# A change to a kernel

A Trainium2 kernel in raw Bass. Each change is traced through the code before it is run; then its result is given, and at the end why.

## The inputs

The reference program's inputs, by name, type and shape:

~~~text
x: float32 [16, 256, 256]
ctx_1024: float32 [16, 120, 256]
L0_attn_qkv_w: float32 [256, 768]
L0_attn_qkv_b: float32 [768]
L0_attn_gate_w: float32 [256, 256]
L0_attn_gate_b: float32 [256]
L0_attn_ln_g: float32 [256]
L0_attn_ln_b: float32 [256]
L0_xattn_Wq: float32 [256, 256]
L0_xattn_bq: float32 [256]
L0_xattn_Wk: float32 [256, 256]
L0_xattn_bk: float32 [256]
L0_xattn_Wv: float32 [256, 256]
L0_xattn_bv: float32 [256]
L0_xattn_Wo: float32 [256, 256]
L0_xattn_bo: float32 [256]
L0_ffn_gate_w: float32 [8, 256]
L0_ffn_w1: float32 [8, 256, 256]
L0_ffn_w2: float32 [8, 256, 256]
L0_ffn_w3: float32 [8, 256, 256]
L0_ffn_w1s: float32 [1, 256, 256]
L0_ffn_w2s: float32 [1, 256, 256]
L0_ffn_w3s: float32 [1, 256, 256]
~~~

## The kernel

This version passes the check below. Parts that the changes do not touch are left out, as marked.

~~~python
from contextlib import ExitStack
import concourse.bass as bass
from concourse import mybir
P = 128
ALU = mybir.AluOpType
ACT = mybir.ActivationFunctionType
AX = mybir.AxisListType
F32 = mybir.dt.float32
BF16 = mybir.dt.bfloat16
I32 = mybir.dt.int32
U32 = mybir.dt.uint32
LN_EPS = 1e-5
DEN_EPS = 1e-6
TOP_K = 2
# ... lines 15 to 38 left out
):
    B, T, D = x.shape
    S = ctx_mem.shape[1]
    E = w13.shape[0]
    HEADS = 16
    HD = D // HEADS
    KC = D // P
    TT = T // P
    NT = B * TT
    HC = P // HD
    QH = HC // 2
    UNITS = TT * KC * 2
# ... lines 51 to 60 stand in the diff
        def sem(name):
            return ctx.enter_context(nc.semaphore(name))
        banks = [ctx.enter_context(nc.psum_tensor(f"bank{i}", [P, 512], F32)) for i in range(8)]
        A, BB, C, DD, EE, FF, GG, HH = banks
        def half(bank):
            return bank[:].rearrange("p (a n) -> p a n", a=2)
# ... lines 67 to 70 left out
        wv_sb = sb("wv_sb", [P, KC, D])
# ... lines 72 to 77 stand in the diff
        bv_row = sb("bv_row", [P, D])
# ... lines 79 to 82 left out
        before = sb("before", [P, P], BF16)
        ones_b = sb("ones_b", [P, P], BF16)
        head_mask = sb("head_mask", [P, HC])
# ... lines 86 to 96 stand in the diff
        rstd1 = sb("rstd1", [P, TT])
        z1 = sb("z1", [P, TT, D])
        xn_t = sb("xn_t", [P, KC, T])
        th = sb("th", [P, KC, T])
        gate = sb("gate", [P, KC, T])
        kg = sb("kg", [P, KC, T])
        kg1 = sb("kg1", [P, KC, T])
        ek = sb("ek", [P, KC, T])
        eq = sb("eq", [P, KC, T])
        q1 = sb("q1", [P, KC, T])
        q_t, k_t = q1, kg1
# ... lines 108 to 114 left out
        k_blk = sb("k_blk", [P, KC, HC, S])
# ... lines 116 to 120 left out
        z2 = sb("z2", [P, TT, D])
        z2_t = sb("z2_t", [P, KC, T])
        q2_t = sb("q2_t", [P, KC, T])
        mx = sb("mx", [P, 2, QH])
# ... lines 125 to 132 stand in the diff
        var3 = sb("var3", [P, TT])
        rstd3 = sb("rstd3", [P, TT])
        z3 = sb("z3", [P, TT, D])
# ... lines 136 to 144 left out
        score = sb("score", [P, TT, TOP_K])
        pick = sb("pick", [P, TT, TOP_K, E])
        pick_b = sb("pick_b", [P, TT, E], BF16)
# ... lines 148 to 155 stand in the diff
        cnt = sb("cnt", [P, E])
        tiles_i = sb("tiles_i", [P, E], I32)
        tiles = sb("tiles", [P, E])
        tile_end = sb("tile_end", [P, E])
        coef = sb("coef", [P, E])
        iota_t = sb("iota_t", [1, EXPERT_TILES])
        tile_e = sb("tile_e", [1, EXPERT_TILES])
# ... lines 163 to 185 stand in the diff
            sem(n) for n in ("stats1_s", "mv1_s", "var1_s", "rstd1_s", "z1_s", "z1t_p", "xnt_s"))
        gate_p, k_p, q_p, v_p, sc_p, av_p = (sem(n) for n in ("gate_p", "k_p", "q_p", "v_p", "sc_p", "av_p"))
        th_s, gate_s, kg_s, kg1_s, ek_s, q1_s, qt_s, kt_s, v_s, at_s, den_s, rden_s, x2_s = (
            sem(n) for n in ("th_s", "gate_s", "kg_s", "kg1_s", "ek_s", "q1_s", "qt_s", "kt_s", "v_s", "at_s", "den_s",
                             "rden_s", "x2_s"))
        ctxt_p, k2_p, v2_p, z2t_p, q2_p, s_p, pt_p, o_p, den2_p, y_p = (
# ... lines 192 to 195 left out
        max_s, sub_s, exp_s, pt_s, rec_s, ot_s, xb_s, x3_s = (
            sem(n) for n in ("max_s", "sub_s", "exp_s", "pt_s", "rec_s", "ot_s", "xb_s", "x3_s"))
        stats3_s, mv3_s, var3_s, rstd3_s, z3_s, z3t_p, x3t_s, lgt_p, lgt_s, lg_p, lg_s = (
            sem(n) for n in ("stats3_s", "mv3_s", "var3_s", "rstd3_s", "z3_s", "z3t_p", "x3t_s", "lgt_p", "lgt_s",
                             "lg_p", "lg_s"))
        top_s, topi_s, topf_s, diff_s, ediff_s, esum_s, erec_s, score_s, pick_s, pickb_s, rank_p = (
            sem(n) for n in ("top_s", "topi_s", "topf_s", "diff_s", "ediff_s", "esum_s", "erec_s", "score_s", "pick_s",
                             "pickb_s", "rank_p"))
        posx_s, base_s, posm_s, posf_s, pos_s, xs_s, scattered = (
# ... lines 205 to 221 stand in the diff
        vectors = (ln_g, ln_b, b_qkv[0:D], b_qkv[D:2 * D], b_gate, bq, bk)
# ... lines 223 to 226 left out
        def after(eng, s, count):
            if not isinstance(count, int) or count > 0:
                eng.wait_ge(s, count)
        def apart(eng):
            eng.nop(nofuse=True)
        @block.sync
        def _(sp):
            sp.dma_start(x_all[:, 0:TT, :], x_v[0]).then_inc(x_in, 16)
# ... lines 235 to 267 stand in the diff
                with nc.allow_non_contiguous_dma(reason="channels onto partitions, once"):
                    act.dma_start(cols[:, i, :], v.rearrange("(c p) -> p c", p=P)).then_inc(cols_in, 16)
# ... lines 270 to 275 stand in the diff
                act.wait_ge(z1t_p, b + 1)
# ... lines 277 to 316 left out
            def q2_scale(b):
                act.wait_ge(q2_p, b + 1)
                after(act, s_p, UNITS * b)
                for c in range(KC):
                    i = act.activation(q2_t[:, c, :], half(DD)[:, c, :], ACT.Identity, bias=cols2[:, 2, c:c + 1],
                                       scale=SCALE)
# ... lines 323 to 326 left out
            def p_copy(b, u):
                j, h0 = (u // 2) % 2, (u // 4) * HC + (u % 2) * QH
                act.wait_ge(pt_p, UNITS * b + u + 1)
                if u == 0:
                    after(act, o_p, b)
                bank = (GG, HH)[u % 2]
                act.copy(p_t[:, h0:h0 + QH, j * P:(j + 1) * P],
# ... lines 334 to 352 stand in the diff
                for u in range(UNITS + 1):
                    if has2 and u < UNITS:
                        soft_exp(j, u)
                    if has1 and u == 0:
                        gate_tanh(i)
                    if has1 and u == 1:
                        k2_bias(i)
                    if has1 and u == 3:
                        q_exp(i)
                    if has3 and u == 5:
                        x3_copy(l)
                    if has2 and 1 <= u < UNITS:
                        p_copy(j, u - 1)
                    if has1 and u == 1:
                        k_exp(i)
                    if more1 and u == 6:
                        norm_t(i + 1)
                if has1:
                    z2_copy(i)
                if has3:
# ... lines 373 to 393 stand in the diff
                after(act, eu_s, n - 1)
                act.activation(eth[:, s, :], (C, DD)[s][:, 0:D], ACT.Tanh, scale=0.5).then_inc(eth_s, 1)
            def tile_copy_h(n, s):
                act.wait_ge(eht_p, n + 1)
# ... lines 398 to 408 stand in the diff
            tile_step(0, 0)
            tile_step(1, 1)
            with act.Fori(1, EXPERT_TILES // 2 - 1) as m:
                n = 2 * m
                tile_step(n, 0)
# ... lines 414 to 426 stand in the diff
            g.memset(ident[:], 1.0)
# ... lines 428 to 430 left out
            g.memset(head_mask[:], 1.0)
# ... lines 432 to 438 stand in the diff
            g.iota(iota_t[:], [[1, EXPERT_TILES]], base=0, channel_multiplier=0,
# ... lines 440 to 445 stand in the diff
                g.affine_select(out=causal3[:, d], in_=causal3[:, d], compare_op=ALU.is_ge, fill=0.0, base=0,
                                pattern=[[1, P]], channel_multiplier=-1)
# ... lines 448 to 451 left out
            g.affine_select(out=head_mask[:], in_=head_mask[:], compare_op=ALU.is_ge, fill=0.0, base=0,
                            pattern=[[-HD, HC]], channel_multiplier=1).then_inc(zeroed, 1)
            pool.wait_ge(zeroed, 2)
# ... lines 455 to 461 stand in the diff
            g.tensor_scalar(cols2[:, 1, :], cols[:, BG, :], 0.5, None, ALU.mult).then_inc(cols_ready, 1)
            g.tensor_scalar(cols2[:, 2, :], cols[:, BQ2, :], SCALE, None, ALU.mult).then_inc(cols_ready, 1)
            def rstd(b, mv, mv_s, var, var_s, out_, out_s, twice, readers):
                pool.wait_ge(mv_s, b + 1)
                apart(pool)
                scale, offset = (1.0 + LN_EPS, LN_EPS * LN_EPS) if twice else (1.0, LN_EPS)
# ... lines 468 to 471 left out
            def k_blocks(b, c):
                pool.wait_ge(k2_s, b + 1)
                after(pool, s_p, UNITS * b - UNITS // KC * (KC - 1 - c))
                g.tensor_tensor(k_blk[:, c], k2[:, c:c + 1, :].to_broadcast([P, HC, S]),
                                head_mask[:].rearrange("p (h a) -> p h a", a=1).to_broadcast([P, HC, S]),
                                ALU.mult).then_inc(kblk_s, 1)
            def residual_bias(b):
                pool.wait_ge(x2_s, b + 1)
                pool.wait_ge(z2_s, b + 1)
                x2 = x_all[:, bass.ds(b * TT, TT), :]
# ... lines 482 to 488 stand in the diff
                for j in range(TT):
                    for k in range(TOP_K):
# ... lines 491 to 497 stand in the diff
                if has2:
                    residual_bias(j)
                if has3:
                    rstd(l, mv3, mv3_s, var3, var3_s, rstd3, rstd3_s, False, z3_s)
                if has1:
                    k_blocks(i, 0)
# ... lines 504 to 554 stand in the diff
                for m in range(KC):
# ... lines 556 to 559 left out
            def project_rows(bank, src, w, c0):
                for j in range(TT):
                    for c in range(KC):
                        i = pe.matmul(half(bank)[:, j, :], src[:, c, j * P:(j + 1) * P], w[:, c, c0:c0 + D],
                                      start=(c == 0), stop=(c == KC - 1))
                return i
# ... lines 566 to 600 left out
            def values(b):
# ... lines 602 to 607 stand in the diff
                pe.matmul(A[:, 0:D + 1], at[:, 2, :], v_ext[:, 1, :], start=False, stop=True).then_inc(av_p, 1)
# ... lines 609 to 627 left out
            def q2_proj(b):
                pe.wait_ge(z2t_s, b + 1)
                pe.wait_ge(x2_s, b + 1)
                project(DD, wq_sb, 0, z2_t).then_inc(q2_p, 1)
            def head_scores(b, u):
                c, j, h0 = u // 4, (u // 2) % 2, (u % 2) * QH
                if u == 0:
                    pe.wait_ge(q2t_s, b + 1)
# ... lines 636 to 641 stand in the diff
                pe.wait_ge(exp_s, UNITS * b + u + 1)
                after(pe, pt_s, UNITS * b + u - 1)
                bank = (GG, HH)[u % 2]
# ... lines 645 to 647 left out
            def head_values(b):
                pe.wait_ge(vpad_s, b + 1)
# ... lines 650 to 655 stand in the diff
                    for c in range(KC):
# ... lines 657 to 663 left out
            def out_proj(b):
                pe.wait_ge(ot_s, b + 1)
                project_rows(C, o_t, wo_sb, 0).then_inc(y_p, 1)
            def z3_turn(b):
                pe.wait_ge(z3_s, b + 1)
                turn_tiles(C, z3).then_inc(z3t_p, 1)
# ... lines 670 to 676 stand in the diff
                pe.wait_ge(lgt_s, b + 1)
                apart(pe)
# ... lines 679 to 681 left out
            def ranks(b):
                pe.wait_ge(pickb_s, b + 1)
                pe.wait_ge(lg_s, b + 1)
                pe.matmul(C[:, 0:E], before[:], pick_b[:, 0, :], start=True, stop=True)
                pe.matmul(C[:, E:2 * E], before[:], pick_b[:, 1, :], start=True, stop=False)
# ... lines 687 to 693 stand in the diff
                if has1:
                    ctx_turn(i)
                if has3:
                    head_values(l)
                for u in range(UNITS + 1):
                    if has2 and u < UNITS:
                        head_scores(j, u)
                    if has1 and u == 0:
                        gate_proj(i)
                    if has1 and u == 1:
                        k2_proj(i)
                    if has3 and u == 5:
                        z3_turn(l)
                    if has1 and u == 3:
                        q_proj(i)
                    if has2 and 1 <= u < UNITS:
                        p_turn(j, u - 1)
                    if has1 and u == 1:
                        k_proj(i)
                    if has3 and u == 2:
# ... lines 714 to 719 stand in the diff
                        values(i)
                    if has3 and u == 6:
                        logits_t(l)
                    if more1 and u == 6:
                        z1_turn(i + 1)
                if has3:
                    logits(l)
                if has1:
# ... lines 728 to 752 stand in the diff
                for c in range(KC):
                    i = pe.transpose((A, BB)[s][:, c * P:(c + 1) * P], xe[:, s, c * P:(c + 1) * P], ident[:])
                i.then_inc(xet_p, 1)
            def tile_up(n, s):
                e = nc.tensor.value_load(tab_e[0:1, bass.ds(n, 1)], min_val=0, max_val=E - 1)
                pe.wait_ge(xet_s, n + 1)
                after(pe, eh_s, n - 1)
                for c in range(KC):
                    i = pe.matmul((C, DD)[s][:], xe_t[:, s, c, :], w13_sb[:, bass.ds(e, 1), c, :].squeeze(1),
                                  start=(c == 0), stop=(c == KC - 1))
                i.then_inc(h_p, 1)
            def tile_turn_h(n, s):
# ... lines 765 to 768 left out
                i.then_inc(eht_p, 1)
            def tile_down(n, s):
                e = nc.tensor.value_load(tab_e[0:1, bass.ds(n, 1)], min_val=0, max_val=E - 1)
                pe.wait_ge(eht_s, n + 1)
                after(pe, ey_s, n - 1)
                for c in range(KC):
# ... lines 775 to 791 stand in the diff
                tile_step(n, 0)
# ... lines 793 to 817 stand in the diff
                after(dve, readers, b)
                apart(dve)
# ... lines 820 to 900 left out
            def soft_shift(b, u):
                bank = (EE, FF)[u % 2][:, 0:QH * S].rearrange("p (h s) -> p h s", h=QH)
# ... lines 903 to 970 left out
            def place(b):
                dve.wait_ge(rank_p, b + 1)
                dve.tensor_tensor(posx[:], C[:, 0:TT * E].rearrange("p (j e) -> p j e", j=TT),
                                  base[:].rearrange("p (a e) -> p a e", a=1).to_broadcast([P, TT, E]),
                                  ALU.add).then_inc(posx_s, 1)
                dve.wait_ge(posx_s, b + 1)
                dve.tensor_tensor(base[:], C[:, 2 * E:3 * E], base[:], ALU.add).then_inc(base_s, 1)
                for k in range(TOP_K):
# ... lines 979 to 991 stand in the diff
                if has2:
                    v_place(j)
                for u in range(UNITS):
                    if has2:
                        soft_shift(j, u)
                    if more1 and u == 0:
                        moments1(i + 1)
                    if has1 and u == 1:
                        k_gated(i)
                        k_plus(i)
                    if has3 and u == 2:
                        residual2(l)
                        moments3(l)
                    if u == 3:
                        if more1:
                            norm1(i + 1)
                        if has1:
                            q_elu(i)
                            k_elu(i)
                        if has3:
                            norm3(l)
                        if has1:
# ... lines 1014 to 1019 stand in the diff
                    if has3 and u == 6:
                        logits_copy(l)
                    if has1 and u == 6:
                        norm2(i)
# ... lines 1024 to 1043 stand in the diff
            dve.wait_ge(tab_step, 1)
            dve.tensor_scalar(tiles_i[:], cnt[:], 1.0 / P, 0.5 - 0.5 / P, ALU.mult, ALU.add).then_inc(tab_step, 1)
# ... lines 1046 to 1064 left out
            dve.tensor_reduce(tile_r[:], past_c, AX.X, ALU.add).then_inc(tab_step, 1)
            dve.tensor_scalar(tab_e[:], tile_e[:], float(E - 1), None, ALU.min).then_inc(tab_step, 1)
            dve.wait_ge(tab_step, t0 + 5)
            dve.scalar_tensor_tensor(out=tile_r[:], in0=iota_t[:], scalar=float(P), in1=tile_r[:], op0=ALU.mult,
# ... lines 1069 to 1089 stand in the diff
                dve.scalar_tensor_tensor(out=eu[:, s, :], in0=eth[:, s, :], scalar=1.0, in1=bank[:, 0:D], op0=ALU.add,
                                         op1=ALU.mult).then_inc(eu_s, 1)
                dve.wait_ge(eu_s, n + 1)
                after(dve, eht_p, n - 1)
                dve.scalar_tensor_tensor(out=eh[:, s, :], in0=eu[:, s, :], scalar=0.5, in1=bank[:, D:2 * D],
# ... lines 1095 to 1132 stand in the diff
    from concourse import mybir as _mybir
# ... lines 1134 to 1163 left out
~~~

## The check

Each version is built for the chip and then run in the instruction-level simulator with its race detector on. The run must end, and the outputs must be finite and agree with the reference within bounds. A version can fail by a data race, a semaphore race, a deadlock, NaN or inf, wrong values, a read of memory that it has not written, or a refusal by the build. The simulator fills memory that was never written with NaN and refuses most reads of bytes that still belong to an earlier tile.

## Change 1, to the kernel above

~~~diff
--- before.py
+++ after.py
@@ -51,10 +51,12 @@
     SCALE = float(HD) ** -0.5
     REGION = B * T + P
     IDLE_ROW = E * REGION
+    ROW = D + 1
+    SPARE_ROW = B * T * TOP_K
     EXPERT_TILES = TOP_K * NT + E
     PR = 4
-    rows_in = nc.dram_tensor("rows_in", (IDLE_ROW + P, D), F32, kind="Internal").ap()
-    rows_out = nc.dram_tensor("rows_out", (EXPERT_TILES * P, D), F32, kind="Internal").ap()
+    rows_in = nc.dram_tensor("rows_in", (IDLE_ROW + P, ROW), F32, kind="Internal").ap()
+    rows_out = nc.dram_tensor("rows_out", (SPARE_ROW + P, D), F32, kind="Internal").ap()
     with ExitStack() as ctx:
         def sb(name, shape, dt=F32):
             return ctx.enter_context(nc.sbuf_tensor(name, shape, dt))
@@ -72,6 +74,9 @@
         wo_sb = sb("wo_sb", [P, KC, D])
         router_sb = sb("router_sb", [P, KC, E])
         w13_sb = sb("w13_sb", [P, E, KC, 2 * D])
+        w2_sb = sb("w2_sb", [P, E, KC, D])
+        w13s_sb = sb("w13s_sb", [P, KC, 2 * D])
+        w2s_sb = sb("w2s_sb", [P, KC, D])
         cols = sb("cols", [P, 8, KC])
         G_, B_, BQ, BK, BG, BQ2, BK2 = range(7)
         cols2 = sb("cols2", [P, 4, KC])
@@ -86,11 +91,8 @@
         pair_ones = sb("pair_ones", [S, 2, 2 * HD])
         minus_half = sb("minus_half", [P, TT])
         iota_e = sb("iota_e", [P, E])
-        zeros = sb("zeros", [P, D])
+        pad_rows = sb("pad_rows", [P, ROW])
         x_all = sb("x_all", [P, NT, D])
-        x3n_t = sb("x3n_t", [P, KC, B * T])
-        pos_f = sb("pos_f", [P, NT, TOP_K])
-        pos_all = sb("pos_all", [P, NT, TOP_K], I32)
         stats1 = sb("stats1", [P, TT, 6])
         mv1 = sb("mv1", [P, TT, 2])
         var1 = sb("var1", [P, TT])
@@ -125,8 +127,6 @@
         pr = sb("pr", [P, PR, QH, S])
         p_full = sb("p_full", [P, HEADS, T])
         p_t = p_full[0:S]
-        assert E * KC * D <= HEADS * T
-        w2_sb = p_full[:].rearrange("p h t -> p (h t)")[:, 0:E * KC * D].rearrange("p (e c n) -> p e c n", e=E, c=KC)
         o_t = sb("o_t", [P, KC, T])
         stats3 = sb("stats3", [P, TT, 6])
         mv3 = sb("mv3", [P, TT, 2])
@@ -148,8 +148,13 @@
         base = sb("base", [P, E])
         posx = sb("posx", [P, TT, E])
         posm = sb("posm", [P, TT, TOP_K, E])
+        pos_f = sb("pos_f", [P, TT, TOP_K])
         pos_cur = sb("pos_cur", [P, TT, TOP_K], I32)
-        xs = sb("xs", [P, TT, TOP_K, D])
+        xs = sb("xs", [P, TT, TOP_K, ROW])
+        dest = sb("dest", [P, TT, TOP_K])
+        x3n_t = sb("x3n_t", [P, KC, T])
+        sth = sb("sth", [P, KC, T])
+        sh = sb("sh", [P, KC, T])
         iota_p = sb("iota_p", [P, 1])
         ebase = sb("ebase", [P, E])
         pad_i = sb("pad_i", [P, E], I32)
@@ -163,23 +168,20 @@
         tile_r = sb("tile_r", [1, EXPERT_TILES])
         tab_e = sb("tab_e", [1, EXPERT_TILES], I32)
         tab_r = sb("tab_r", [1, EXPERT_TILES], I32)
-        assert EXPERT_TILES * E <= 2 * KC * T and KC * 3 * D <= KC * HC * S
+        assert 2 * EXPERT_TILES * E <= PR * QH * S
         pr_flat = pr[:].rearrange("p a h s -> p (a h s)")
         past, past_c = (pr_flat[0:1, k * EXPERT_TILES * E:(k + 1) * EXPERT_TILES * E]
                         .rearrange("p (n e) -> p n e", e=E) for k in range(2))
-        assert NT * TOP_K * (E - 1) <= KC * T and 2 * EXPERT_TILES * E + NT * TOP_K <= PR * QH * S
-        beyond, beyond_c = (t[:].rearrange("p c t -> p (c t)")[:, 0:NT * TOP_K * (E - 1)]
-                            .rearrange("p (n e) -> p n e", e=E - 1) for t in (ek, q1))
-        moved = pr_flat[:, 2 * EXPERT_TILES * E:2 * EXPERT_TILES * E + NT * TOP_K]
-        k_blk_flat = k_blk[:].rearrange("p c h s -> p (c h s)")
-        w13s_sb = k_blk_flat[:, 0:KC * 2 * D].rearrange("p (c n) -> p c n", c=KC)
-        w2s_sb = k_blk_flat[:, KC * 2 * D:KC * 3 * D].rearrange("p (c n) -> p c n", c=KC)
-        xe, xe_t, eth, eu, eh, eh_t, ey = (t[:] for t in (z1, xn_t, th, gate, kg, kg1, ek))
+        xe = sb("xe", [P, 2, ROW])
+        dest_all = sb("dest_all", [P, EXPERT_TILES])
+        dest_i = sb("dest_i", [P, 2], I32)
+        xe_t, eth, eu, eh, eh_t, ey = (t[:] for t in (xn_t, th, gate, kg, kg1, ek))
         xe_t = xe_t.rearrange("p s (c t) -> p s c t", c=KC)
         eh_t = eh_t.rearrange("p s (c t) -> p s c t", c=KC)
-        sth, su, sh, sum1, sum2, fin = (t[:] for t in (eq, q1, q_t, k_t, z2, z3))
-        got = xs[:].rearrange("p j k d -> p (j k) d")
-        pos_now = sb("pos_now", [P, TT, TOP_K], I32)
+        GOT = 4
+        assert B % GOT == 0 and GOT * TT * TOP_K * D <= HEADS * T
+        got = p_full[:].rearrange("p h t -> p (h t)")[:, 0:GOT * TT * TOP_K * D].rearrange(
+            "p (g j k d) -> p g j k d", g=GOT, j=TT, k=TOP_K)
         x_in, ctx_in, w_in, cols_in, exp_w_in = (sem(n) for n in ("x_in", "ctx_in", "w_in", "cols_in", "exp_w_in"))
         cols_ready, const, zeroed = sem("cols_ready"), sem("const"), sem("zeroed")
         stats1_s, mv1_s, var1_s, rstd1_s, z1_s, z1t_p, xnt_s = (
@@ -205,17 +207,20 @@
             sem(n) for n in ("posx_s", "base_s", "posm_s", "posf_s", "pos_s", "xs_s", "scattered"))
         base0_s, vones_s, padi_s, padded, idle_in, tab_step, tab_s = (
             sem(n) for n in ("base0_s", "vones_s", "padi_s", "padded", "idle_in", "tab_step", "tab_s"))
-        moved_s = sem("moved_s")
         shared_in, w2_in = sem("shared_in"), sem("w2_in")
         xe_in = [sem("xe_in0"), sem("xe_in1")]
-        xet_p, xet_s, h_p, eth_s, eu_s, eh_s, eht_p, eht_s, ey_p, ey_s, ey_out = (
+        ey_out = [sem("ey_out0"), sem("ey_out1")]
+        xet_p, xet_s, h_p, eth_s, eu_s, eh_s, eht_p, eht_s, ey_p, ey_s, dest_s = (
             sem(n) for n in ("xet_p", "xet_s", "h_p", "eth_s", "eu_s", "eh_s", "eht_p", "eht_s", "ey_p", "ey_s",
-                             "ey_out"))
-        a_p, b_p, sth_s, su_s, sh_s, sy_p, posn_s, got_s, sum1_s, sum2_s, fin_s, fin_out = (
-            sem(n) for n in ("a_p", "b_p", "sth_s", "su_s", "sh_s", "sy_p", "posn_s", "got_s", "sum1_s", "sum2_s",
-                             "fin_s", "fin_out"))
+                             "dest_s"))
+        a_p, b_p, sth_s, su_s, sh_s, sy_p, x4_s = (
+            sem(n) for n in ("a_p", "b_p", "sth_s", "su_s", "sh_s", "sy_p", "x4_s"))
+        xdest_s, dstep_s, sum1_s, fin_s, fin_out, dest0_s = (
+            sem(n) for n in ("xdest_s", "dstep_s", "sum1_s", "fin_s", "fin_out", "dest0_s"))
+        got_in = [sem(f"got_in{k}") for k in range(GOT)]
         x_v = x.rearrange("b (j p) d -> b p j d", p=P)
         out_v = out.rearrange("b (j p) d -> b p j d", p=P)
+        got_v = rows_out[0:SPARE_ROW, :].rearrange("(b j p k) d -> b p j k d", j=TT, p=P, k=TOP_K)
         weights = ((wg_sb, w_gate), (wqkv_sb, w_qkv), (wk_sb, wk_t), (wv_sb, wv_t), (wq_sb, wq_t), (wo_sb, wo_t),
                    (router_sb, router_t))
         shared_weights = ((w13s_sb, w13s), (w2s_sb, w2s))
@@ -235,33 +240,36 @@
             sp.dma_start(ctx_sb[:], ctx_mem[0]).then_inc(ctx_in, 16)
             for dst, src in weights:
                 sp.dma_start(dst[:], src.rearrange("(c p) n -> p c n", p=P)).then_inc(w_in, 16)
+            for dst, src in shared_weights:
+                sp.dma_start(dst[:], src.rearrange("(c p) n -> p c n", p=P)).then_inc(shared_in, 16)
             with sp.Fori(1, B) as b:
                 sp.wait_ge(x_in, 16 * b)
                 sp.dma_start(x_all[:, bass.ds(b * TT, TT), :], x_v[bass.ds(b, 1)].squeeze(0)).then_inc(x_in, 16)
                 sp.wait_ge(ctxt_p, b)
                 sp.dma_start(ctx_sb[:], ctx_mem[bass.ds(b, 1)].squeeze(0)).then_inc(ctx_in, 16)
-            sp.wait_ge(o_p, B)
-            sp.dma_start(w2_sb, w2.rearrange("e (c p) n -> p e c n", p=P)).then_inc(w2_in, 16)
-            sp.wait_ge(s_p, UNITS * B)
-            for dst, src in shared_weights:
-                sp.dma_start(dst, src.rearrange("(c p) n -> p c n", p=P)).then_inc(shared_in, 16)
             sp.wait_ge(scattered, 16 * B * TT * TOP_K)
             sp.wait_ge(padded, 16 * E)
             sp.wait_ge(idle_in, 16)
             sp.wait_ge(tab_s, 1)
             def load_tile(n, s):
                 row = nc.sync.value_load(tab_r[0:1, bass.ds(n, 1)], min_val=0, max_val=IDLE_ROW)
-                after(sp, xet_p, n - 1)
+                after(sp, xet_s, n - 1)
                 sp.dma_start(xe[:, s, :], rows_in[bass.ds(row, P), :]).then_inc(xe_in[s], 16)
             load_tile(0, 0)
             load_tile(1, 1)
             with sp.Fori(1, EXPERT_TILES // 2) as m:
                 load_tile(2 * m, 0)
                 load_tile(2 * m + 1, 1)
-            with sp.Fori(0, B) as b:
-                sp.wait_ge(fin_s, b + 1)
-                sp.dma_start(out_v[bass.ds(b, 1)].squeeze(0), fin).then_inc(fin_out, 16)
-            sp.wait_ge(fin_out, 16 * B)
+            sp.wait_ge(ey_out[0], 8 * EXPERT_TILES)
+            sp.wait_ge(ey_out[1], 8 * EXPERT_TILES)
+            def load_got(b, k):
+                after(sp, fin_s, b - GOT + 1)
+                sp.dma_start(got[:, k], got_v[bass.ds(b, 1)].squeeze(0)).then_inc(got_in[k], 16)
+            for b in range(GOT):
+                load_got(b, b)
+            with sp.Fori(1, B // GOT) as m:
+                for k in range(GOT):
+                    load_got(GOT * m + k, k)
         @block.scalar
         def _(act):
             for i, v in enumerate(vectors):
@@ -270,6 +278,7 @@
             for dst, v in rows:
                 act.dma_start(dst[:], v.rearrange("(a d) -> a d", a=1).to_broadcast([P, D])).then_inc(cols_in, 16)
             act.dma_start(w13_sb[:], w13.rearrange("e (c p) n -> p e c n", p=P)).then_inc(exp_w_in, 16)
+            act.dma_start(w2_sb[:], w2.rearrange("e (c p) n -> p e c n", p=P)).then_inc(exp_w_in, 16)
             act.wait_ge(cols_in, N_COLS)
             act.wait_ge(cols_ready, 4)
             def norm_t(b):
@@ -334,19 +343,24 @@
                          bank[0:S, :].rearrange("s (h t) -> s h t", h=QH)).then_inc(pt_s, 1)
             def x3_copy(b):
                 act.wait_ge(z3t_p, b + 1)
-                act.copy(x3n_t[:, :, bass.ds(b * T, T)], half(C)).then_inc(x3t_s, 1)
+                after(act, b_p, b)
+                act.copy(x3n_t[:], half(C)).then_inc(x3t_s, 1)
             def scale_rows(b):
                 act.wait_ge(score_s, b + 1)
                 after(act, scattered, 16 * TT * TOP_K * b)
                 for j in range(TT):
                     for k in range(TOP_K):
-                        i = act.activation(xs[:, j, k, :], z3[:, j, :], ACT.Copy, scale=score[:, j, k:k + 1])
+                        i = act.activation(xs[:, j, k, 0:D], z3[:, j, :], ACT.Copy, scale=score[:, j, k:k + 1])
                 i.then_inc(xs_s, 1)
+            def shared_tanh(b):
+                act.wait_ge(a_p, b + 1)
+                after(act, sh_s, b)
+                act.activation(sth[:], half(EE), ACT.Tanh, scale=0.5).then_inc(sth_s, 1)
             def router_exp(b):
                 act.wait_ge(diff_s, b + 1)
                 after(act, score_s, b)
                 act.activation(ediff[:], diff[:], ACT.Exp).then_inc(ediff_s, 1)
-            def turn(i, has1, has2, has3, more1):
+            def turn(i, has1, has2, has3, more1, has4=True):
                 j, l = i - 1, i - 2
                 if has1:
                     ctx_copy(i)
@@ -373,21 +387,25 @@
                     router_exp(l)
                 if has2:
                     p_copy(j, UNITS - 1)
+                if has3:
+                    shared_tanh(l)
                 if has1:
                     q2_scale(i)
                 if has3:
                     scale_rows(l)
             norm_t(0)
-            for i in range(3):
-                turn(i, True, i >= 1, i >= 2, True)
-            with act.Fori(3, B - 1) as i:
+            for i in range(4):
+                turn(i, True, i >= 1, i >= 2, True, i >= 3)
+            with act.Fori(4, B - 1) as i:
                 turn(i, True, True, True, True)
             turn(B - 1, True, True, True, False)
             turn(B, False, True, True, False)
             turn(B + 1, False, False, True, False)
+            turn(B + 2, False, False, False, False)
             def tile_copy_x(n, s):
                 act.wait_ge(xet_p, n + 1)
                 after(act, h_p, n - 1)
+                act.copy(dest_all[:, bass.ds(n, 1)], xe[:, s, D:D + 1])
                 act.copy(xe_t[:, s], (A, BB)[s][:, 0:D].rearrange("p (c t) -> p c t", c=KC)).then_inc(xet_s, 1)
             def tile_tanh(n, s):
                 act.wait_ge(h_p, n + 1)
@@ -398,11 +416,11 @@
                 after(act, ey_p, n - 1)
                 act.copy(eh_t[:, s], (EE, FF)[s][:, 0:D].rearrange("p (c t) -> p c t", c=KC)).then_inc(eht_s, 1)
             def tile_step(n, s, ahead2=True, ahead1=True):
+                if ahead1:
+                    tile_tanh(n + 1, 1 - s)
                 if ahead2:
                     tile_copy_x(n + 2, s)
                 tile_copy_h(n, s)
-                if ahead1:
-                    tile_tanh(n + 1, 1 - s)
             tile_copy_x(0, 0)
             tile_copy_x(1, 1)
             tile_tanh(0, 0)
@@ -414,13 +432,10 @@
                 tile_step(n + 1, 1)
             tile_step(EXPERT_TILES - 2, 0, ahead2=False)
             tile_step(EXPERT_TILES - 1, 1, ahead2=False, ahead1=False)
-            def shared_tanh(b):
-                act.wait_ge(a_p, b + 1)
-                after(act, su_s, b)
-                act.activation(sth, half(A), ACT.Tanh, scale=0.5).then_inc(sth_s, 1)
-            shared_tanh(0)
-            with act.Fori(1, B) as b:
-                shared_tanh(b)
+            with act.Fori(0, B) as b:
+                act.wait_ge(fin_s, b + 1)
+                act.dma_start(out_v[bass.ds(b, 1)].squeeze(0), x_all[:, bass.ds(b * TT, TT), :]).then_inc(fin_out, 16)
+            act.wait_ge(fin_out, 16 * B)
         @block.gpsimd
         def _(pool):
             g = nc.gpsimd
@@ -432,7 +447,9 @@
             g.memset(pair_ones[:], 0.0)
             g.memset(minus_half[:], -0.5)
             g.memset(v_pad[:], 0.0)
-            g.memset(zeros[:], 0.0)
+            g.memset(pad_rows[:], 0.0)
+            g.iota(dest[:], [[P * TOP_K, TT], [1, TOP_K]], base=0, channel_multiplier=TOP_K,
+                   allow_small_or_imprecise_dtypes=True)
             g.iota(iota_e[:], [[1, E]], base=0, channel_multiplier=0, allow_small_or_imprecise_dtypes=True)
             g.iota(ebase[:], [[REGION, E]], base=0, channel_multiplier=0, allow_small_or_imprecise_dtypes=True)
             g.iota(iota_p[:], [[0, 1]], base=0, channel_multiplier=1, allow_small_or_imprecise_dtypes=True)
@@ -440,6 +457,8 @@
                    allow_small_or_imprecise_dtypes=True)
             g.memset(v_ext[:, :, D:D + 1], 1.0).then_inc(zeroed, 1)
             pool.wait_ge(zeroed, 1)
+            g.iota(pad_rows[:, D:ROW], [[0, 1]], base=SPARE_ROW, channel_multiplier=1,
+                   allow_small_or_imprecise_dtypes=True)
             g.affine_select(out=ident[:], in_=ident[:], compare_op=ALU.is_equal, fill=0.0, base=0,
                             pattern=[[-1, P]], channel_multiplier=1)
             for d in (0, 2):
@@ -455,7 +474,7 @@
             g.affine_select(out=head_mask[:], in_=head_mask[:], compare_op=ALU.is_ge, fill=0.0, base=HD - 1,
                             pattern=[[HD, HC]], channel_multiplier=-1).then_inc(const, 1)
             pool.wait_ge(const, 1)
-            g.dma_start(rows_in[IDLE_ROW:IDLE_ROW + P, :], zeros[:]).then_inc(idle_in, 16)
+            g.dma_start(rows_in[IDLE_ROW:IDLE_ROW + P, :], pad_rows[:]).then_inc(idle_in, 16)
             pool.wait_ge(cols_in, N_COLS)
             g.memset(cols2[:, 3, :], 0.5).then_inc(cols_ready, 1)
             g.tensor_scalar(cols2[:, 0, :], cols[:, BQ, :], 1.0, None, ALU.add).then_inc(cols_ready, 1)
@@ -482,7 +501,16 @@
                 g.tensor_tensor(x2, x2,
                                 bo_row[:].rearrange("p (a d) -> p a d", a=1).to_broadcast([P, TT, D]),
                                 ALU.add).then_inc(xb_s, 1)
+            def mark_rows(b):
+                after(pool, scattered, 16 * TT * TOP_K * b)
+                after(pool, dstep_s, b)
+                apart(pool)
+                g.tensor_copy(xs[:, :, :, D:ROW].squeeze(3), dest[:]).then_inc(xdest_s, 1)
+                pool.wait_ge(xdest_s, b + 1)
+                apart(pool)
+                g.tensor_scalar(dest[:], dest[:], float(T * TOP_K), None, ALU.add).then_inc(dstep_s, 1)
             def scatter(b):
+                pool.wait_ge(xdest_s, b + 1)
                 pool.wait_ge(xs_s, b + 1)
                 pool.wait_ge(pos_s, b + 1)
                 apart(pool)
@@ -491,7 +519,7 @@
                         g.indirect_dma_start(
                             out=rows_in[:], out_offset=bass.IndirectOffsetOnAxis(ap=pos_cur[:, j, k:k + 1], axis=0),
                             in_=xs[:, j, k, :], in_offset=None).then_inc(scattered, 16)
-            def turn(i, has1, has2, has3, more1):
+            def turn(i, has1, has2, has3, more1, has4=True):
                 j, l = i - 1, i - 2
                 if more1:
                     rstd(i + 1, mv1, mv1_s, var1, var1_s, rstd1, rstd1_s, True, z1_s)
@@ -504,51 +532,37 @@
                     rstd(i, mv2, mv2_s, var2, var2_s, rstd2, rstd2_s, False, z2_s)
                     k_blocks(i, 1)
                 if has3:
+                    mark_rows(l)
                     scatter(l)
             rstd(0, mv1, mv1_s, var1, var1_s, rstd1, rstd1_s, True, z1_s)
-            for i in range(3):
-                turn(i, True, i >= 1, i >= 2, True)
-            with pool.Fori(3, B - 1) as i:
+            for i in range(4):
+                turn(i, True, i >= 1, i >= 2, True, i >= 3)
+            with pool.Fori(4, B - 1) as i:
                 turn(i, True, True, True, True)
             turn(B - 1, True, True, True, False)
             turn(B, False, True, True, False)
             turn(B + 1, False, False, True, False)
+            turn(B + 2, False, False, False, False)
             pool.wait_ge(padi_s, 1)
             for e in range(E):
                 g.indirect_dma_start(out=rows_in[:], out_offset=bass.IndirectOffsetOnAxis(ap=pad_i[:, e:e + 1], axis=0),
-                                     in_=zeros[:], in_offset=None).then_inc(padded, 16)
+                                     in_=pad_rows[:], in_offset=None).then_inc(padded, 16)
             def store_tile(n, s):
+                pool.wait_ge(xet_s, n + 1)
+                after(pool, ey_out[s], (n - s) * 8)
+                apart(pool)
+                g.tensor_copy(dest_i[:, s:s + 1], dest_all[:, bass.ds(n, 1)]).then_inc(dest_s, 1)
+                pool.wait_ge(dest_s, n + 1)
                 pool.wait_ge(ey_s, n + 1)
-                after(pool, ey_out, 16 * n)
-                g.dma_start(rows_out[bass.ds(n * P, P), :], ey[:, s, :]).then_inc(ey_out, 16)
+                apart(pool)
+                g.indirect_dma_start(out=rows_out[:],
+                                     out_offset=bass.IndirectOffsetOnAxis(ap=dest_i[:, s:s + 1], axis=0),
+                                     in_=ey[:, s, :], in_offset=None).then_inc(ey_out[s], 16)
             store_tile(0, 0)
             store_tile(1, 1)
             with pool.Fori(1, EXPERT_TILES // 2) as m:
                 store_tile(2 * m, 0)
                 store_tile(2 * m + 1, 1)
-            pool.wait_ge(ey_out, 16 * EXPERT_TILES)
-            pool.wait_ge(moved_s, 4)
-            def gather(b):
-                after(pool, got_s, 16 * TT * TOP_K * b)
-                g.tensor_copy(pos_now[:], pos_all[:, bass.ds(b * TT, TT), :]).then_inc(posn_s, 1)
-                pool.wait_ge(posn_s, b + 1)
-                after(pool, sum1_s, b)
-                apart(pool)
-                for j in range(TT):
-                    for k in range(TOP_K):
-                        g.indirect_dma_start(
-                            out=got[:, j * TOP_K + k, :], out_offset=None, in_=rows_out[:],
-                            in_offset=bass.IndirectOffsetOnAxis(ap=pos_now[:, j, k:k + 1], axis=0),
-                        ).then_inc(got_s, 16)
-                pool.wait_ge(got_s, 16 * TT * TOP_K * (b + 1))
-                g_v = got.rearrange("p (j k) d -> p j k d", k=TOP_K)
-                g.tensor_tensor(sum1, g_v[:, :, 0, :], g_v[:, :, 1, :], ALU.add).then_inc(sum1_s, 1)
-                pool.wait_ge(sum1_s, b + 1)
-                after(pool, fin_s, b)
-                g.tensor_tensor(sum2, sum1, x_all[:, bass.ds(b * TT, TT), :], ALU.add).then_inc(sum2_s, 1)
-            gather(0)
-            with pool.Fori(1, B) as b:
-                gather(b)
         @block.tensor
         def _(pe):
             def project(bank, w, c0, src, n=T):
@@ -602,6 +616,7 @@
                 pe.wait_ge(at_s, b + 1)
                 pe.wait_ge(v_s, b + 1)
                 pe.wait_ge(kg_s, b + 1)
+                after(pe, x4_s, b - 2)
                 pe.wait_ge(q1_s, b + 1)
                 pe.matmul(DD[:, 0:D + 1], at[:, 0, :], v_ext[:, 0, :], start=True, stop=True)
                 pe.matmul(A[:, 0:D + 1], at[:, 1, :], v_ext[:, 0, :], start=True, stop=False)
@@ -636,6 +651,8 @@
                 if u % 4 == 0:
                     pe.wait_ge(kblk_s, KC * b + c + 1)
                 after(pe, sub_s, UNITS * b + u - 1)
+                if u < 2:
+                    after(pe, (su_s, sh_s)[u], b - 1)
                 pe.matmul((EE, FF)[u % 2][:, 0:QH * S], q2_t[:, c, j * P:(j + 1) * P],
                           k_blk[:, c, h0:h0 + QH, :], start=True, stop=True).then_inc(s_p, 1)
             def p_turn(b, u):
@@ -650,6 +667,8 @@
                 pe.wait_ge(pt_s, UNITS * (b + 1))
                 if not isinstance(b, int) or b + 2 <= B:
                     pe.wait_ge(q2t_s, b + 2 if not isinstance(b, int) else min(b + 2, B))
+                if isinstance(b, int):
+                    after(pe, x4_s, b - 1)
                 for bank, w, done in ((DD, pair_ones, den2_p), (C, None, o_p)):
                     if w is None:
                         after(pe, base_s, b)
@@ -670,7 +689,7 @@
             def logits_t(b):
                 pe.wait_ge(x3t_s, b + 1)
                 for c in range(KC):
-                    i = pe.matmul(C[0:E, 0:T], router_sb[:, c, :], x3n_t[:, c, bass.ds(b * T, T)],
+                    i = pe.matmul(C[0:E, 0:T], router_sb[:, c, :], x3n_t[:, c, :],
                                   start=(c == 0), stop=(c == KC - 1))
                 i.then_inc(lgt_p, 1)
             def logits(b):
@@ -687,7 +706,21 @@
                 pe.matmul(C[:, E:2 * E], ones_b[:], pick_b[:, 0, :], start=False, stop=True)
                 pe.matmul(C[:, 2 * E:3 * E], ones_b[:], pick_b[:, 0, :], start=True, stop=False)
                 pe.matmul(C[:, 2 * E:3 * E], ones_b[:], pick_b[:, 1, :], start=False, stop=True).then_inc(rank_p, 1)
-            def turn(i, has1, has2, has3, more1):
+            def shared_up(b, bank, w0, done):
+                pe.wait_ge(x3t_s, b + 1)
+                pe.wait_ge(sub_s, UNITS * (b + 2) if not isinstance(b, int) else UNITS * min(b + 2, B))
+                for m in range(KC):
+                    for c in range(KC):
+                        i = pe.matmul(half(bank)[:, m, :], w13s_sb[:, c, w0 + m * P:w0 + (m + 1) * P],
+                                      x3n_t[:, c, :], start=(c == 0), stop=(c == KC - 1))
+                i.then_inc(done, 1)
+            def shared_down(b):
+                pe.wait_ge(sh_s, b + 1)
+                pe.wait_ge(kg_s, b + 4 if not isinstance(b, int) else min(b + 4, B))
+                if isinstance(b, int):
+                    pe.wait_ge(rec_s, min(b + 2, B))
+                project_rows(DD, sh, w2s_sb, 0).then_inc(sy_p, 1)
+            def turn(i, has1, has2, has3, more1, has4=True):
                 j, l = i - 1, i - 2
                 if has2:
                     v2_proj(j)
@@ -714,6 +747,8 @@
                         out_proj(l)
                     if has1 and u == 3:
                         v_proj(i)
+                    if has4 and u == 4:
+                        shared_down(i - 3)
                     if has1 and u == 4:
                         scores(i)
                     if has1 and u == 5:
@@ -728,25 +763,28 @@
                     z2_turn(i)
                 if has2:
                     p_turn(j, UNITS - 1)
+                if has3:
+                    shared_up(l, EE, 0, a_p)
                 if has1:
                     q2_proj(i)
                 if has3:
+                    shared_up(l, FF, D, b_p)
                     ranks(l)
             pe.wait_ge(const, 1)
             pe.wait_ge(w_in, 16 * len(weights))
             z1_turn(0)
-            for i in range(3):
-                turn(i, True, i >= 1, i >= 2, True)
-            with pe.Fori(3, B - 1) as i:
+            for i in range(4):
+                turn(i, True, i >= 1, i >= 2, True, i >= 3)
+            with pe.Fori(4, B - 1) as i:
                 turn(i, True, True, True, True)
             turn(B - 1, True, True, True, False)
             turn(B, False, True, True, False)
             turn(B + 1, False, False, True, False)
-            pe.wait_ge(exp_w_in, 16)
-            pe.wait_ge(w2_in, 16)
+            turn(B + 2, False, False, False, False)
+            pe.wait_ge(exp_w_in, 32)
             pe.wait_ge(tab_s, 1)
             pe.wait_ge(base_s, B)
-            pe.wait_ge(x3_s, B)
+            pe.wait_ge(x4_s, B)
             def tile_turn_x(n, s):
                 pe.wait_ge(xe_in[s], (n - s) * 8 + 16)
                 after(pe, xet_s, n - 1)
@@ -775,17 +813,18 @@
                     i = pe.matmul((GG, HH)[s][:, 0:D], eh_t[:, s, c, :], w2_sb[:, bass.ds(e, 1), c, :].squeeze(1),
                                   start=(c == 0), stop=(c == KC - 1))
                 i.then_inc(ey_p, 1)
-            def tile_step(n, s, ahead2=True, ahead1=True):
+            def tile_step(n, s, ahead2=True, ahead1=True, behind=True):
+                if ahead1:
+                    tile_up(n + 1, 1 - s)
                 if ahead2:
                     tile_turn_x(n + 2, s)
+                if behind:
+                    tile_down(n - 1, 1 - s)
                 tile_turn_h(n, s)
-                if ahead1:
-                    tile_up(n + 1, 1 - s)
-                tile_down(n, s)
             tile_turn_x(0, 0)
             tile_turn_x(1, 1)
             tile_up(0, 0)
-            tile_step(0, 0)
+            tile_step(0, 0, behind=False)
             tile_step(1, 1)
             with pe.Fori(1, EXPERT_TILES // 2 - 1) as m:
                 n = 2 * m
@@ -793,25 +832,7 @@
                 tile_step(n + 1, 1)
             tile_step(EXPERT_TILES - 2, 0, ahead2=False)
             tile_step(EXPERT_TILES - 1, 1, ahead2=False, ahead1=False)
-            pe.wait_ge(shared_in, 32)
-            pe.wait_ge(xet_s, EXPERT_TILES)
-            def shared_up(b):
-                after(pe, sh_s, b)
-                for bank, w0, done in ((A, 0, a_p), (BB, D, b_p)):
-                    for m in range(KC):
-                        for c in range(KC):
-                            i = pe.matmul(half(bank)[:, m, :], w13s_sb[:, c, w0 + m * P:w0 + (m + 1) * P],
-                                          x3n_t[:, c, bass.ds(b * T, T)], start=(c == 0), stop=(c == KC - 1))
-                    i.then_inc(done, 1)
-            def shared_down(b):
-                pe.wait_ge(sh_s, b + 1)
-                after(pe, fin_s, b)
-                project_rows(C, sh, w2s_sb, 0).then_inc(sy_p, 1)
-            shared_up(0)
-            shared_down(0)
-            with pe.Fori(1, B) as b:
-                shared_up(b)
-                shared_down(b)
+            tile_down(EXPERT_TILES - 1, 1)
         @block.vector
         def _(dve):
             def moments(b, stats, stats_s, mv, mv_s, readers):
@@ -979,13 +1000,26 @@
                     i = dve.tensor_tensor(posm[:, :, k, :], pick[:, :, k, :], posx[:], ALU.mult)
                 i.then_inc(posm_s, 1)
                 dve.wait_ge(posm_s, b + 1)
-                pos_b = pos_f[:, bass.ds(b * TT, TT), :]
-                dve.tensor_reduce(pos_b, posm[:], AX.X, ALU.add).then_inc(posf_s, 1)
+                dve.tensor_reduce(pos_f[:], posm[:], AX.X, ALU.add).then_inc(posf_s, 1)
                 dve.wait_ge(posf_s, b + 1)
                 after(dve, scattered, 16 * TT * TOP_K * b)
                 apart(dve)
-                dve.tensor_copy(pos_cur[:], pos_b).then_inc(pos_s, 1)
-            def turn(i, has1, has2, has3, more1):
+                dve.tensor_copy(pos_cur[:], pos_f[:]).then_inc(pos_s, 1)
+            def shared_gate(b):
+                dve.wait_ge(sth_s, b + 1)
+                dve.scalar_tensor_tensor(out=sth[:], in0=sth[:], scalar=1.0, in1=half(EE), op0=ALU.add,
+                                         op1=ALU.mult).then_inc(su_s, 1)
+            def shared_mult(b):
+                dve.wait_ge(su_s, b + 1)
+                dve.wait_ge(b_p, b + 1)
+                after(dve, sy_p, b)
+                dve.scalar_tensor_tensor(out=sh[:], in0=sth[:], scalar=0.5, in1=half(FF), op0=ALU.mult,
+                                         op1=ALU.mult).then_inc(sh_s, 1)
+            def residual3(b):
+                dve.wait_ge(sy_p, b + 1)
+                x3 = x_all[:, bass.ds(b * TT, TT), :]
+                dve.tensor_tensor(x3, half(DD), x3, ALU.add).then_inc(x4_s, 1)
+            def turn(i, has1, has2, has3, more1, has4=True):
                 j, l = i - 1, i - 2
                 if has3:
                     soft_divide(l)
@@ -1014,6 +1048,8 @@
                             v_bias(i)
                     if has1 and u == 4:
                         mask(i)
+                    if has4 and u == 4:
+                        residual3(i - 3)
                     if has1 and u == 5:
                         residual1(i)
                         moments2(i)
@@ -1024,20 +1060,23 @@
                 if has3:
                     choose(l)
                     score_rows(l)
+                    shared_gate(l)
                     place(l)
+                    shared_mult(l)
             dve.wait_ge(const, 1)
             dve.wait_ge(cols_in, N_COLS)
             dve.tensor_copy(base[:], ebase[:]).then_inc(base0_s, 1)
             dve.wait_ge(base0_s, 1)
             moments1(0)
             norm1(0)
-            for i in range(3):
-                turn(i, True, i >= 1, i >= 2, True)
-            with dve.Fori(3, B - 1) as i:
+            for i in range(4):
+                turn(i, True, i >= 1, i >= 2, True, i >= 3)
+            with dve.Fori(4, B - 1) as i:
                 turn(i, True, True, True, True)
             turn(B - 1, True, True, True, False)
             turn(B, False, True, True, False)
             turn(B + 1, False, False, True, False)
+            turn(B + 2, False, False, False, False)
             dve.wait_ge(base_s, B)
             dve.tensor_scalar(pad_i[:], base[:], iota_p[:, 0:1], None, ALU.add).then_inc(padi_s, 1)
             dve.tensor_tensor(cnt[:], base[:], ebase[:], ALU.subtract).then_inc(tab_step, 1)
@@ -1069,21 +1108,6 @@
                                      op1=ALU.add).then_inc(tab_step, 1)
             dve.wait_ge(tab_step, t0 + 6)
             dve.tensor_scalar(tab_r[:], tile_r[:], float(IDLE_ROW), None, ALU.min).then_inc(tab_s, 1)
-            n_pos = NT * TOP_K
-            pos_flat = pos_f[:].rearrange("p n k -> p (n k)")
-            pos_wide = pos_flat.rearrange("p (n a) -> p n a", a=1).to_broadcast([P, n_pos, E - 1])
-            dve.tensor_tensor(beyond, pos_wide,
-                              ebase[:, 1:E].rearrange("p (a e) -> p a e", a=1).to_broadcast([P, n_pos, E - 1]),
-                              ALU.is_ge).then_inc(moved_s, 1)
-            dve.wait_ge(moved_s, 1)
-            dve.tensor_tensor(beyond_c, beyond,
-                              coef[:, 0:E - 1].rearrange("p (a e) -> p a e", a=1).to_broadcast([P, n_pos, E - 1]),
-                              ALU.mult).then_inc(moved_s, 1)
-            dve.wait_ge(moved_s, 2)
-            dve.tensor_reduce(moved, beyond_c, AX.X, ALU.add).then_inc(moved_s, 1)
-            dve.wait_ge(moved_s, 3)
-            dve.tensor_tensor(pos_all[:].rearrange("p n k -> p (n k)"), pos_flat, moved,
-                              ALU.subtract).then_inc(moved_s, 1)
             def tile_silu(n, s):
                 bank = (C, DD)[s]
                 dve.wait_ge(eth_s, n + 1)
@@ -1095,38 +1119,37 @@
                                          op0=ALU.mult, op1=ALU.mult).then_inc(eh_s, 1)
             def tile_copy_y(n, s):
                 dve.wait_ge(ey_p, n + 1)
-                after(dve, ey_out, 16 * (n - 1))
+                after(dve, ey_out[s], (n - s) * 8)
                 dve.tensor_copy(ey[:, s, :], (GG, HH)[s][:, 0:D]).then_inc(ey_s, 1)
             dve.wait_ge(kt_s, B)
             dve.wait_ge(h_p, 1)
             tile_silu(0, 0)
+            tile_silu(1, 1)
             def tile_pair(n):
+                tile_copy_y(n - 1, 1)
                 tile_silu(n + 1, 1)
                 tile_copy_y(n, 0)
                 tile_silu(n + 2, 0)
-                tile_copy_y(n + 1, 1)
-            tile_pair(0)
+            tile_copy_y(0, 0)
+            tile_silu(2, 0)
             with dve.Fori(1, EXPERT_TILES // 2 - 1) as m:
                 tile_pair(2 * m)
+            tile_copy_y(EXPERT_TILES - 3, 1)
             tile_silu(EXPERT_TILES - 1, 1)
             tile_copy_y(EXPERT_TILES - 2, 0)
             tile_copy_y(EXPERT_TILES - 1, 1)
-            def shared_expert(b):
-                dve.wait_ge(sth_s, b + 1)
-                dve.scalar_tensor_tensor(out=su, in0=sth, scalar=1.0, in1=half(A), op0=ALU.add,
-                                         op1=ALU.mult).then_inc(su_s, 1)
-                dve.wait_ge(su_s, b + 1)
-                dve.wait_ge(b_p, b + 1)
-                after(dve, sy_p, b)
-                dve.scalar_tensor_tensor(out=sh, in0=su, scalar=0.5, in1=half(BB), op0=ALU.mult,
-                                         op1=ALU.mult).then_inc(sh_s, 1)
-                dve.wait_ge(sy_p, b + 1)
-                dve.wait_ge(sum2_s, b + 1)
-                after(dve, fin_out, 16 * b)
-                dve.tensor_tensor(fin, half(C), sum2, ALU.add).then_inc(fin_s, 1)
-            shared_expert(0)
-            with dve.Fori(1, B) as b:
-                shared_expert(b)
+            def add_got(b, k):
+                dve.wait_ge(got_in[k], (b - k) * (16 // GOT) + 16)
+                x4 = x_all[:, bass.ds(b * TT, TT), :]
+                apart(dve)
+                dve.tensor_tensor(x4, got[:, k, :, 0, :], x4, ALU.add).then_inc(sum1_s, 1)
+                dve.wait_ge(sum1_s, b + 1)
+                dve.tensor_tensor(x4, got[:, k, :, 1, :], x4, ALU.add).then_inc(fin_s, 1)
+            for b in range(GOT):
+                add_got(b, b)
+            with dve.Fori(1, B // GOT) as m:
+                for k in range(GOT):
+                    add_got(GOT * m + k, k)
 def kernel(**inputs):
     import numpy as _np
     import concourse.bacc as _bacc
~~~

### Trace

1. Hunks in order.
- Constants `ROW`, `SPARE_ROW`; `rows_in` gains a column; `rows_out` is now indexed by destination.
- `w2_sb`, `w13s_sb`, `w2s_sb` become SBUF tensors of their own; `pad_rows` replaces `zeros`; `x3n_t`, `pos_f` shrink to one batch; new `dest`, `sth`, `sh`, `xe`, `dest_all`, `dest_i`; `got` aliases `p_full`.
- Semaphores: `ey_out[2]`, `got_in[4]`, `x4_s`, `xdest_s`, `dstep_s`, `dest_s`; `moved_s` removed.
- Sync: the `shared_in` loads move to the start; late `w2` load removed; `load_tile` waits on `xet_s`; `load_got` added.
- Scalar: `w2` on `exp_w_in`; `x3_copy`; `shared_tanh` inside `turn` (bank EE); `dest_all` copy; `tile_step` reordered; output stores.
- GpSimd: iotas for `dest`, `pad_rows`; `mark_rows`; indirect `store_tile`; `gather` removed.
- Tensor: `x4_s`, `su_s`, `sh_s` waits; `shared_up` (EE, FF) and `shared_down` (DD) inside `turn`; `tile_step` reordered; old shared block removed.
- Vector: `shared_gate`, `shared_mult`, `residual3`, reordered tile loop, `add_got`.

2. Shapes. `half(bank)` gives 2 x 256, `UNITS = TT*KC*2` with `u` up to 7, and `(C, DD)[s][:]` takes 2*D = 512 columns: D = 256, T = 256, KC = TT = 2, UNITS = 8.

3. Waits that leave with the removed tensor block: `pe.wait_ge(shared_in, 32)`, `pe.wait_ge(xet_s, EXPERT_TILES)`, `after(pe, sh_s, b)`, `after(pe, fin_s, b)`; a hunk above, `pe.wait_ge(w2_in, 16)`. The `w2` load is now covered by `pe.wait_ge(exp_w_in, 32)`: two DMAs, 16 each, full count. Is `shared_in` waited on anywhere else? The writer is `sp.dma_start(dst[:], ...).then_inc(shared_in, 16)`, twice. The new `shared_up` holds `pe.wait_ge(x3t_s, b + 1)` and `pe.wait_ge(sub_s, ...)`; `shared_down` holds `sh_s`, `kg_s`, `rec_s`. The tensor prologue, printed in full, holds `const` and `pe.wait_ge(w_in, 16 * len(weights))`. No added line waits on `shared_in`, and the one printed wait is deleted.

4. Does `w_in` cover the shared loads? `w_in` reaches 112 from the seven weight DMAs; the shared loads are issued after them and count on another semaphore. It says nothing of them.

5. Does a later sync DMA cover them? In `sp.Fori(1, B)`, b = 1 issues `x_all` and `ctx_sb` loads after the shared ones, and `shared_up(0)` at turn i = 2 depends on `x_in` and `ctx_in` through compute chains. The Trainium skill, "DMA: Bandwidth & Descriptors", states that completion is not FIFO per issuing engine and that the ordering a kernel author has is the DMA's own completion semaphore; placing DMAs on one queue is no substitute. So the chain orders `shared_up(0)` after those later DMAs, not after the writes of `w13s_sb`. First reads: turn 2, `pe.matmul(half(bank)[:, m, :], w13s_sb[:, c, w0 + m * P:...], x3n_t[:, c, :])`; turn 3, `project_rows(DD, sh, w2s_sb, 0)`. Both read bytes whose DMA write has no semaphore edge to them. The data has most likely landed by then, so values would be right, but the pair is unordered on every schedule.

6. EE and FF in the batch loop. `shared_up(0, EE)` at turn 2 waits `sub_s >= 16`, all `soft_shift` of batch 1. The line of `soft_exp` that names its source is left out; if it reads EE, the preceding `p_turn(j, 7)` waits `exp_s >= 8j + 8` and closes that too. Next writer: `head_scores(2, 0)` at turn 3 waits `su_s >= 1`, after `shared_gate(0)`, which itself waited `sth_s`; u = 1 waits `sh_s >= 1`. ScalarE's EE read ends before VectorE's begins. Last trip: l = B-1 waits `UNITS * min(b + 2, B)` = 8B, reachable.

7. DD. `shared_down(0)` at turn 3, u = 4, waits `kg_s >= 4` and `rec_s >= 2`; `soft_divide(1)` opens turn 3 on VectorE. In the `Fori` the `rec_s` wait is absent; `k_gated(i)` follows `soft_divide(l)` on VectorE, and the lines naming DD's readers are left out. `values(3)` at u = 5 waits `x4_s >= 1`, raised by `residual3(0)` at u = 4 of the same turn, which waits only `sy_p`. No cycle: `sh_s >= 1` came at the end of turn 2.

8. `x3n_t`. `x3_copy(1)` waits `b_p >= 1`; the FF matmuls come after the EE and logits matmuls, and matmuls complete in program order, so all readers are done. `sth`: `shared_tanh(1)` waits `sh_s >= 1`. `sh`: `shared_mult(1)` waits `sy_p >= 1`. These close.

9. `dest` and `xs`. The iota precedes the `zeroed` increment and wait. `mark_rows(0)`: copy into column D, `xdest_s` = 1, wait, add 512, `dstep_s` = 1. b = 1 waits `scattered >= 64` and `dstep_s >= 1`. Row index b*512 + j*256 + 2p + k matches `got_v`'s `(b j p k)`. `scale_rows` writes columns 0:D, disjoint from D. `pad_rows[:, D:ROW]` follows `zeroed >= 1` and precedes `const`. Pad rows go to `SPARE_ROW + p`; two in-flight stores on slots 0 and 1 can both name such a row, a possible DRAM overlap late in the run.

10. Expert tiles. `xe` reload n waits `xet_s >= n-1`, raised by the second copy of `tile_copy_x(n-2)`, behind the `dest_all` copy in ScalarE's queue; `xet_p` implies `xe_in[s]`. `store_tile(2, 0)` waits `ey_out[0] >= 16`, freeing `dest_i[:, 0]`; `tile_copy_y(2, 0)` waits the same. Final count per slot: EXPERT_TILES/2 * 16 = 8*EXPERT_TILES. Order: TensorE up0, up1, turn_x2, turn_h0, up2 (needs `eh_s >= 1`), turn_x3, down0, turn_h1; VectorE silu0, silu1, copy_y0, silu2; ScalarE tanh0, tanh1, copy_x2, copy_h0, tanh2. silu1 needs `eht_p >= 0`; copy_y0 needs down0, which needs copy_h0: all reachable. down1 comes in step 2 before `tile_copy_y(1, 1)` is needed by down3. Nothing blocks.

11. `got`. `add_got(4, 0)` waits `got_in[0] >= 4*4 + 16 = 32`, the second load; `load_got(4, 0)` waits `fin_s >= 1`. `p_full` readers ended before `tab_s`. `add_got` is ordered after `residual3` through `pe.wait_ge(x4_s, B)` and `dve.wait_ge(h_p, 1)`. Stores wait `fin_s >= b + 1`, total `16 * B`.

12. Space. Added per partition: `w2_sb` E*2048 bytes, shared weights 6144, `sth` and `sh` 4096, `xe` 2056, `x3n_t` 2048. Freed: `x3n_t` B*2048. With `B % 4 == 0`, `Fori(4, B - 1)` and the old bound E <= 8, the net is small or negative; several tensors are left out, so no total can be formed.

13. Weighing. The dropped `shared_in` wait of steps 3 to 5 leaves the DMA writes of `w13s_sb` and `w2s_sb` unordered against TensorE reads from turn 2 on, certain on every schedule and earlier than the possible spare-row overlap of step 9. A build refusal for space cannot be shown from the printed lines. The forecast is a data race on `w13s_sb` at `shared_up(0, EE, ...)`.

Verdict before the run: it fails with a data race (chance of passing: 8 in 100).

### Result

The version failed with a data race.

~~~text
RaceCondition: Single-core race (core 0)
WRITE(rows_out) without proper synchronization with prior op WRITE(rows_out) that updates ey_out1 to 544, but this WRITE only waited on ey_out1 >= 528. Both are SDMA packets (numbered per (queue, engine) ring, over the whole run, in the order their producers registered them): prior is packet #140 on SWDGE queue 0 (qPoolDynamic) engine 0; current is packet #141 on SWDGE queue 0 (qPoolDynamic) engine 0: same ring (engine 0), but no packet from #140 up to (not including) #141 carries DMB or WB, and a bit on the later packet itself orders nothing before it. Remedy: DMB or WB on the earlier packet  [cut]
Prior Instruction I-1304 :  PL DMACopy out=[dt.float32@rows_out_set:[[256, 8320], [1, 256]]] in=[dt.float32@ek_set+256:[[512, 128], [1, 256]], dt.int32@dest_i_set+1:[[2, 128], [1, 1]], R[Pool_last_index_1302]] queue=qPoolDynamic mode=Copy oob_is_err=True cce_op=AluOpType.bypass single_packet=False ant_dge_precooked=False  update:S[ey_out1]+=16
Current Instruction I-1288 :  PL DMACopy out=[dt.float32@rows_out_set:[[256, 8320], [1, 256]]] in=[dt.float32@ek_set:[[512, 128], [1, 256]], dt.int32@dest_i_set:[[2, 128], [1, 1]], R[Pool_last_index_1286]] queue=qPoolDynamic mode=Copy oob_is_err=True cce_op=AluOpType.bypass single_packet=False ant_dge_precooked=False  update:S[ey_out0]+=16
~~~

## Trying a fix

Step 9 named this overlap: adjacent stores share spare rows. `ey_out1` 544 is tile 67's completion; tile 68 inherits only 528. Each store must also await the other slot's previous store: `(n + s) * 8`. One wait covers both slots; separate spare rows need index arithmetic.

~~~diff
--- before.py
+++ after.py
@@ -555,4 +555,5 @@
                 pool.wait_ge(dest_s, n + 1)
                 pool.wait_ge(ey_s, n + 1)
+                after(pool, ey_out[1 - s], (n + s) * 8)
                 apart(pool)
                 g.indirect_dma_start(out=rows_out[:],
~~~

Slot 0 now waits for `8 * n` on `ey_out[1]`, slot 1 for `8 * (n + 1)` on `ey_out[0]`: exactly the stores already issued on the other slot. Every earlier store has then landed, so any shared row is ordered. No cycle arises, since store n waits only for older stores, and no space is added. The remaining risk is a fault in the `got` phase, which the failing run may not have reached. Chance of passing: 80 in 100.

The patched version passed the check.

The run confirms that ordering each store behind the other slot's previous store clears the report, and the `got` phase ran clean; the patched version was not run on a chip. The reported race is removed with more order than needed: "Each store must also await" is too strong, since stores that name no common spare row need no such wait. The overlap of two stores in flight is given up.

## Why change 1 failed

A shared ring does not order two writes: the message says so, and the Trainium skill, "DMA: Bandwidth & Descriptors", agrees: the order left to a kernel author is the completion semaphore. The original kernel was protected twice: disjoint rows, `rows_out[bass.ds(n * P, P), :]`, and `after(pool, ey_out, 16 * n)`. Only the checker objects: `got_v` reads `rows_out[0:SPARE_ROW, :]`, so the contested rows are never read. By the printed lines the added waits therefore change no output.

The trace in hindsight. The forecast was right, by a wrong cause. Step 9 held the real overlap but called it "possible", and step 13 ranked it second.

Steps 5 and 13 are false: "unordered on every schedule", "certain on every schedule". The patched version adds no `shared_in` wait and drew no report. The DMA page states that a semaphore increment lands after every earlier write of that SDMA engine. The later 128-partition `x_all` load uses all 16 engines, so its full `x_in` count likely covers the shared loads. Some of the waits that carry this to TensorE are left out, and the chip was not run.

Steps 6, 7 and 11 rested in part on left-out lines. Step 7 goes too far where it says that the lines naming DD's readers are left out: `q2_scale` and `residual3` are printed and read `half(DD)`. The space doubt of step 12 is settled: the build succeeded.

When stores take their destination rows from an index and each slot has its own completion semaphore, check whether two stores in flight on different slots can name one row, padding and idle rows included, since a slot's wait does not cover the store still in flight on the other slot.
